# A change to a kernel

A Trainium2 kernel in raw Bass. Each change is traced through the code before it is run; then its result is given, and at the end why.

## The inputs

From the reference program:

~~~python
kernel_name = 'mk_vit_tower_cls_d1_tok_img256_3e24b0'
~~~

The reference program's inputs, by name, type and shape:

~~~text
x: float32 [32, 256, 64, 64]
cls_tok: float32 [1, 1, 256]
L0_tok_ln_q_w: float32 [256]
L0_tok_ln_q_b: float32 [256]
L0_tok_Wq: float32 [256, 256]
L0_tok_ln_kv_w: float32 [256]
L0_tok_ln_kv_b: float32 [256]
L0_tok_Wkv: float32 [512, 256]
L0_tok_proj_w: float32 [256, 256]
L0_tok_proj_b: float32 [256]
L0_attn_W_ih: float32 [256, 256]
L0_attn_W_hh: float32 [256, 256]
L0_attn_b_ih: float32 [256]
L0_attn_b_hh: float32 [256]
L0_ffn_router_w: float32 [8, 256]
L0_ffn_w1: float32 [8, 256, 256]
L0_ffn_b1: float32 [8, 256]
L0_ffn_w2: float32 [8, 256, 256]
L0_ffn_b2: float32 [8, 256]
~~~

## The kernel

This version passes the check below. Parts that the changes do not touch are left out, as marked.

~~~python
from contextlib import ExitStack
import concourse.bass as bass
from concourse import mybir
P = 128
F32 = mybir.dt.float32
F16 = mybir.dt.float16
ALU = mybir.AluOpType
ACT = mybir.ActivationFunctionType
X = mybir.AxisListType.X
B, C, IMG, STRIDE = 32, 256, 64, 4
HEADS, E = 8, 8
NPIX = STRIDE * STRIDE
D = C // HEADS
CC = C // P
TOKS = (IMG // STRIDE) ** 2
UNITS = B * TOKS // P
HALVES = TOKS // P
GP = P // NPIX
G = P // GP
PIX = P * NPIX
XBUF = 4
TS = 4
SUB = TS * NPIX
SUBS = PIX // SUB
XPARTS = 4
WSC = 64.0
# ... lines 27 to 33 stand in the diff
TILES = [(2 * P * n + E * (WIDE - 1)) // WIDE for n in SIZES]
# ... lines 35 to 40 stand in the diff
    def __init__(self, j, k):
        self.j, self.k = j, k
# ... lines 43 to 45 left out
class Unit(Turn):
    width = XBUF
    def __init__(self, j, k):
        super().__init__(j, k)
        self.x = k % XBUF
        self.c = k % XC
    def before(self, n=1):
        return Unit(self.j, self.k - n)
def wait(eng, sem, unit, per, plus):
# ... lines 55 to 57 left out
    eng.wait_ge(sem, v)
def wait_all(eng, waits):
    values = [(sem, unit.count(per, plus)) for sem, unit, per, plus in waits]
    for _, v in values:
        eng.compute_val(v)
    for sem, v in values:
# ... lines 64 to 75 stand in the diff
def vit_tower(nc, xc_in, xp_in, cls_tok, ln_q_w, ln_q_b, wqT, ln_kv_w, ln_kv_w_col, ln_kv_b, wk, wvT, projT, proj_b,
              wihT, whhT, b_ih, b_hh, routerT, w1, b1, w2, b2, ident_in, spread_in, fold_in, pick_in, own_in, iota_in, tri_in, tile_in, before_in, out):
    base_dram = nc.dram_tensor("base_dram", [T_ALL, P, C], F32, kind="Internal").ap()
    rows_dram = nc.dram_tensor("rows_dram", [T_ALL, P, C], F32, kind="Internal").ap()
    xs_dram = [nc.dram_tensor(f"xs{g}_dram", [TILES[g] * WIDE, C], F32, kind="Internal").ap() for g in GROUPS]
    ys_dram = [nc.dram_tensor(f"ys{g}_dram", [TILES[g] * WIDE, C], F32, kind="Internal").ap() for g in GROUPS]
    ctx = ExitStack()
    with ctx:
        def sb(name, shape, dt=F32):
            return ctx.enter_context(nc.sbuf_tensor(name, shape, dt))
        def sem(name):
            return ctx.enter_context(nc.semaphore(name))
        ident = sb("ident", [P, P])
        cls_row = sb("cls_row", [B, C])
# ... lines 90 to 92 left out
        held = sb("held", [P, 1])
        half_neg = sb("half_neg", [P, G])
# ... lines 95 to 101 stand in the diff
        tri16 = sb("tri16", [P, P], F16)
        ones16 = sb("ones16", [P, P], F16)
        lg_all = sb("lg_all", [P, T_ALL, E])
# ... lines 105 to 119 left out
        def sa(name, shape, dt=F32):
            return stage_a.enter_context(nc.sbuf_tensor(name, shape, dt))
# ... lines 122 to 133 left out
        wv_s = sa("wv_s", [P, CC, C])
        pj_s = sa("pj_s", [P, CC, C])
# ... lines 136 to 142 stand in the diff
        qst = sa("qst", [P, 6])
        qmv = sa("qmv", [P, 2])
# ... lines 145 to 170 left out
        h_ve = sa("h_ve", [P, 1])
        h_rs = sa("h_rs", [P, 1])
# ... lines 173 to 186 stand in the diff
        names = """consts_in mem_set prep_pe prep_act prep_dve cls_pe cls_dve cls_pool w_ready
            rT_ps rT_done q_stat q_var q_ve_done q_rs_done rn_done rc_done rn_ps rnT_done q_ps qT_done u_ps u_done
            st_done px_ve_done px_done wide_done own_done rep_ps rep_done s_ps s_masked c_ps sc_done c_max c_sub ex_done
            p_sum p_rec p_done pt_ps pd_done z_ps z_done zt_ps zT_done a_ps aT_done pj_ps h_done h_stat h_var h_ve_done h_rs_done
            xn_done nt_ps xnT_done h_ps hT_done ht_ps h2_done clsH_done
            zero_set cls_turned e_stat e_var e_ve e_rs tok_done base_done et_ps tokT_done lg_ps lg_done
            tri_done ones_set route le_done oh_done rk_ps rk_done slots_done tab etab_done w_hi w_lo""".split()
        s = {n: sem(n) for n in names}
        xc_sem = [sem(f"xc{i}_in") for i in range(XC)]
        base_out = [sem(f"base{i}_out") for i in range(2)]
        row_out = [sem(f"row{i}_out") for i in range(2)]
        clear = [sem(f"rows{g}_clear") for g in GROUPS]
        xrow_in = [sem(f"xrow{i}_in") for i in range(RX)]
        sent = [sem(f"xrow{i}_sent") for i in range(RX)]
        w1_in, w2_in = sem("w1_in"), sem("w2_in")
        xp_sem = [sem(f"xp{i}_in") for i in range(XBUF)]
# ... lines 203 to 221 left out
        def wait_xc(eng, u):
            eng.wait_ge(xc_sem[u.c], XPARTS * 16 * (u.k // XC + 1))
        def wait_xp(eng, u):
            eng.wait_ge(xp_sem[u.x], XPARTS * (u.j * 16 + (u.k // XBUF + 1) * 16))
        def load_xc(sp, i, n):
            for q in range(XPARTS):
                c, h = q // 2, q % 2 * (PIX // 2)
                sp.dma_start(xc[i][:, c, h:h + PIX // 2], xc_in[n, :, c, h:h + PIX // 2]).then_inc(xc_sem[i], 16)
        def load_xp(sp, i, n):
# ... lines 231 to 236 stand in the diff
        def load_row(sp, t, xrow=xrow, xrow_in=xrow_in, sent=sent, first=0):
            i, n = (t - first) % len(xrow), (t - first) // len(xrow)
            if n > 0:
                sp.wait_ge(sent[i], 32 * n)
            row_ready(sp, t)
            sp.dma_start(xrow[i][:, :], rows_dram[t]).then_inc(xrow_in[i], 16)
        def scatter(pool, t, xrow=xrow, xrow_in=xrow_in, sent=sent, first=0):
# ... lines 244 to 249 left out
            for k in range(2):
                pool.indirect_dma_start(xs_dram[g], bass.IndirectOffsetOnAxis(ap=slot_u[k][0:n, t:t + 1], axis=0),
                                        xrow[i][0:n, :], None).then_inc(sent[i], 16)
# ... lines 253 to 274 left out
        def ranks_out(act, g, bank):
            n = (SIZES[g] + 1) * E
            act.wait_ge(s["rk_ps"], g + 1)
            act.activation(ranks_s[:, 0:n], bank[:, 256:256 + n], ACT.Copy).then_inc(s["rk_done"], 1)
# ... lines 279 to 357 left out
        def _(sp):
# ... lines 359 to 376 left out
            for dst, src in loads:
                sp.dma_start(dst, src).then_inc(s["consts_in"], 16)
# ... lines 379 to 393 left out
            def slot(sp, u, front, mid, back, end, late):
# ... lines 395 to 399 left out
                if mid and v.k + XC < UNITS:
                    wait(sp, s["s_ps"], v, 1, 1)
                    load_xc(sp, v.c, v.k + XC)
                if u.k == UNITS - 1:
                    sp.wait_ge(s["s_ps"], UNITS - 2)
                    for e in range(E):
                        sp.dma_start(w1_in_s[:, e, :, :], w1[e].rearrange("(c p) n -> p c n", p=P)).then_inc(w1_in, 16)
                if u.k == UNITS:
                    sp.wait_ge(s["s_ps"], UNITS - 1)
                    for e in range(E):
                        sp.dma_start(w2_in_s[:, e, :, :], w2[e].rearrange("(c p) n -> p c n", p=P)).then_inc(w2_in, 16)
# ... lines 411 to 425 stand in the diff
            pool.memset(ones16[:, :], 1.0).then_inc(s["ones_set"], 1)
            pool.memset(avg, 1.0 / C).then_inc(s["mem_set"], 1)
            pool.memset(half_neg[:, :], -0.5).then_inc(s["mem_set"], 1)
# ... lines 429 to 434 left out
            pool.tensor_tensor(crs, cve, half_neg[0:B, 0:1], ALU.pow).then_inc(s["cls_pool"], 1)
            def mean_scale(pool, u):
                wait(pool, s["q_ve_done"], u, 1, 1)
                pool.tensor_tensor(q_rs[:, :], q_ve[:, :], half_neg[:, 0:1], ALU.pow).then_inc(s["q_rs_done"], 1)
            def mean_base(pool, u):
# ... lines 440 to 443 left out
                pool.tensor_tensor(rc[u.x][:, :], rT[:, :], cvec[:, :], ALU.add).then_inc(s["rc_done"], 1)
            def pixel_scale(pool, u):
# ... lines 446 to 448 left out
                pool.tensor_tensor(rs_px[:, :], px_ve[:, :], half_neg[:, :], ALU.pow).then_inc(s["px_done"], 1)
                wait(pool, s["px_done"], u, 1, 1)
                wait(pool, s["rep_ps"], u, 1, 0)
                pool.tensor_tensor(rs_wide[:, :, :], rs_px[:, :].unsqueeze(2).to_broadcast([P, G, HEADS]),
                                   ones[:, :].unsqueeze(1).to_broadcast([P, G, HEADS]), ALU.mult).then_inc(s["wide_done"], 1)
                wait(pool, s["pd_done"], u, 1, -1)
                pool.tensor_tensor(rs_own[u.two][:, :, :], rs_px[:, :].unsqueeze(2).to_broadcast([P, G, TS]),
                                   own[:, :].unsqueeze(1).to_broadcast([P, G, TS]), ALU.mult).then_inc(s["own_done"], 1)
            def token_scale(pool, w):
                wait(pool, s["h_ve_done"], w, 1, 1)
                pool.tensor_tensor(h_rs[:, :], h_ve[:, :], half_neg[:, 0:1], ALU.pow).then_inc(s["h_rs_done"], 1)
            def keep_cls(pool, z):
# ... lines 461 to 472 stand in the diff
                    mean_scale(pool, u)
                    mean_base(pool, u)
                if late:
                    route_scale(pool, u.k - 4)
# ... lines 477 to 488 left out
        def _(act):
# ... lines 490 to 494 left out
            act.activation(vb_col, FB[:, 0:CC], ACT.Copy).then_inc(s["prep_act"], 1)
            act.activation(qb_col[:, :], FB[:, 8:8 + CC], ACT.Copy).then_inc(s["prep_act"], 1)
            act.wait_ge(s["cls_pe"], 1)
            act.activation(xnT[:, :, P:P + 1], SB[:, 0:CC * B].rearrange("p (c b) -> p c b", b=B)[:, :, 0:1],
                           ACT.Copy).then_inc(s["w_ready"], 1)
            def mean_out(act, u):
# ... lines 501 to 503 left out
                act.activation(rT[:, :], FB[:, 0:C], ACT.Copy).then_inc(s["rT_done"], 1)
            def rn_out(act, u):
                wait(act, s["rn_ps"], u, 1, 1)
                act.activation(rnT[:, :, :].rearrange("p c t -> p (c t)"), FB[:, 0:C], ACT.Copy).then_inc(s["rnT_done"], 1)
            def q_out(act, u):
                wait(act, s["q_ps"], u, 1, 1)
                for m in range(CC):
                    act.activation(qT[:, m, :], FB[:, m * P:(m + 1) * P], ACT.Identity, bias=qb_col[:, m:m + 1]).then_inc(s["qT_done"], 1)
            def u_out(act, u):
                wait(act, s["u_ps"], u, 1, 1)
                wait(act, s["s_ps"], u, 1, -1)
                uv = u_s[u.two][:, :, :, :, :].rearrange("p c g (m k) t -> p k m (c g) t", k=4)
                for k in range(4):
                    act.activation(uv[:, k, :, :, :], BIG[k][:, :].rearrange("p (m a t) -> p m a t", m=CC, t=TS),
                                   ACT.Copy).then_inc(s["u_done"], 1)
            def rep_out(act, u):
                wait(act, s["rep_ps"], u, 1, 1)
                wait(act, s["sc_done"], u, 1, 0)
                act.activation(rs_rep[:, :], SB[:, 0:P], ACT.Copy).then_inc(s["rep_done"], 1)
# ... lines 523 to 525 left out
            def z_out(act, v, fills):
                for f in fills:
                    r, half = f % 2, f // 2
                    wait(act, s["z_ps"], v, 2, half + 1)
                    act.activation(z_s[:, r, 2 * half:2 * half + 2, :].rearrange("p a c -> p (a c)"), BIG[2 * r + half][:, :],
                                   ACT.Copy).then_inc(s["z_done"], 1)
            def zT_out(act, w, f):
                r, c = f // 2, f % 2
                wait(act, s["zt_ps"], w, 4, f + 1)
                act.activation(zT[:, c, :, :].rearrange("p h (a r t) -> p r h a t", r=2, t=TS)[:, r, :, :, :],
                               BIG[f][:, :].rearrange("p (a h t) -> p h a t", h=HEADS, t=TS), ACT.Copy).then_inc(s["zT_done"], 1)
            def a_out(act, w):
                wait(act, s["a_ps"], w, 1, 1)
                act.activation(aT[:, :, :].rearrange("p c t -> p (c t)"), AB[:, 0:C], ACT.Copy, scale=C ** 0.5).then_inc(s["aT_done"], 1)
            def xn_out(act, z):
                wait(act, s["nt_ps"], z, 1, 1)
                wait(act, s["h_ps"], z, 1, 0)
                act.activation(xnT[:, :, 0:P], RB[:, 0:C].rearrange("p (c t) -> p c t", t=P), ACT.Copy).then_inc(s["xnT_done"], 1)
            def hidden(act, z):
                wait(act, s["h_ps"], z, 1, 1)
                n = P + 1 if z.two == 0 else P
                if z.two == 0:
                    b = z.j * HALVES + z.k // HALVES
                    if not (isinstance(b, int) and b == 0):
                        act.wait_ge(s["clsH_done"], b)
# ... lines 551 to 563 stand in the diff
                    act.wait_ge(w1_in, 16 * E)
                if k == 2:
                    act.wait_ge(s["z_ps"], 2 * (UNITS - 2))
                    act.wait_ge(w2_in, 16 * E)
                src, dst = (w1_in_s, w1h) if k < 2 else (w2_in_s, w2h)
                for e in range(k % 2 * 4, k % 2 * 4 + 4):
                    act.activation(dst[:, e, :, :], src[:, e, :, :], ACT.Copy, scale=WSC).then_inc(s["w_hi"], 1)
            def slot(act, u, front, mid, back, end, late):
# ... lines 572 to 590 left out
                if front:
                    u_out(act, u)
# ... lines 593 to 603 stand in the diff
                    if part == 4:
                        ranks_out(act, g, FB)
                if front:
# ... lines 607 to 614 stand in the diff
            mm = pe.matmul
            pe.wait_ge(s["consts_in"], 16 * (NCONST + 1))
            pe.wait_ge(s["mem_set"], 6)
            for m in range(CC):
                for c in range(CC):
                    last = mm(FB[:, m:m + 1], raw_v[:, c, m * P:(m + 1) * P], lkv_b[:, c:c + 1],
# ... lines 621 to 642 left out
            def means(pe, u):
                wait_xp(pe, u)
                wait(pe, s["qT_done"], u, 2, 0)
                wait(pe, s["lg_done"], u, 1, -4)
# ... lines 647 to 738 left out
            def turn_xn(pe, z):
                wait(pe, s["xn_done"], z, 1, 1)
                wait(pe, s["h2_done"], z, 1, 0)
# ... lines 742 to 744 left out
            def recur(pe, z, m):
# ... lines 746 to 749 left out
                for c in range(CC):
                    mm(o, hh_s[:, c, m * P:(m + 1) * P], hT[z.two][:, c, 0:n], start=(c == 0), stop=False)
                for c in range(CC):
                    last = mm(o, ih_s[:, c, m * P:(m + 1) * P], xnT[:, c, 0:n], start=False, stop=(c == CC - 1))
                if m == CC - 1:
                    last.then_inc(s["h_ps"], 1)
            def turn_h(pe, z):
                wait(pe, s["hT_done"], z, 2, 2)
# ... lines 758 to 785 stand in the diff
                    score(pe, v)
                if back:
# ... lines 788 to 808 left out
                    recur(pe, z, 0)
                    recur(pe, z, 1)
# ... lines 811 to 823 stand in the diff
                        route_ranks(pe, g, FB)
                if mid:
# ... lines 826 to 830 left out
        def _(dve):
# ... lines 832 to 840 left out
            dve.bn_stats(cst, cls_row[:, :]).then_inc(s["cls_dve"], 1)
            dve.wait_ge(s["cls_dve"], 1)
            dve.bn_aggr(cmv, cst).then_inc(s["cls_dve"], 1)
            dve.wait_ge(s["cls_dve"], 2)
            dve.tensor_scalar(cve, cmv[:, 1:2], EPS, None, ALU.add).then_inc(s["cls_dve"], 1)
            dve.wait_ge(s["cls_pool"], 1)
            dve.tensor_scalar(cxn, cls_row[:, :], cmv[:, 0:1], crs, ALU.subtract, ALU.mult).then_inc(s["cls_dve"], 1)
# ... lines 848 to 858 left out
            dve.tensor_tensor(cvec[:, :], RB[:, 0:C], projb_row, ALU.add).then_inc(s["w_ready"], 1)
            def stats(dve, u, pairs):
                for j in pairs:
# ... lines 862 to 864 left out
                    dve.bn_stats(st[:, j, :], xp[u.x][:, 2 * j:2 * j + 2, :].rearrange("p i c -> p c i")).then_inc(s["st_done"], 1)
# ... lines 866 to 886 left out
            def logits_in(dve, v):
# ... lines 888 to 893 left out
                dve.tensor_tensor(sc[:, :, :], sc[:, :, :], mx[:, :].unsqueeze(2).to_broadcast([P, GP, NPIX]),
                                  ALU.subtract).then_inc(s["c_sub"], 1)
            def total(dve, v):
                wait(dve, s["ex_done"], v, 1, 1)
                dve.tensor_reduce(den[:, :], ex[:, :, :], X, ALU.add).then_inc(s["p_sum"], 1)
            def divide(dve, v):
# ... lines 900 to 902 left out
                dve.tensor_tensor(pr[:, :, :], ex[:, :, :], rden[:, :].unsqueeze(2).to_broadcast([P, GP, NPIX]),
                                  ALU.mult).then_inc(s["p_done"], 1)
            def spread_p(dve, v):
# ... lines 906 to 908 left out
                dve.tensor_tensor(pd[:, :, :, :],
                                  SB[:, 0:P].rearrange("p (g h) -> p g h", h=HEADS).unsqueeze(3).to_broadcast([P, G, HEADS, TS]),
                                  rs_own[v.two][:, :, :].unsqueeze(2).to_broadcast([P, G, HEADS, TS]), ALU.mult).then_inc(s["pd_done"], 1)
            def token_stats(dve, w):
                wait(dve, s["pj_ps"], w, 1, 1)
                wait(dve, s["rc_done"], w, 1, 1)
                wait(dve, s["h2_done"], w, 1, -1)
                dve.tensor_tensor(h_s[w.two][:, :], AB[:, 0:C], rc[w.x][:, :], ALU.add).then_inc(s["h_done"], 1)
                wait(dve, s["h_done"], w, 1, 1)
                dve.bn_stats(hst[:, :], h_s[w.two][:, :]).then_inc(s["h_stat"], 1)
# ... lines 919 to 921 left out
                dve.bn_aggr(hmv[:, :], hst[:, :]).then_inc(s["h_var"], 1)
                wait(dve, s["h_var"], w, 1, 1)
                dve.tensor_scalar(h_ve[:, :], hmv[:, 1:2], EPS, None, ALU.add).then_inc(s["h_ve_done"], 1)
            def token_norm(dve, z):
                wait(dve, s["h_rs_done"], z, 1, 1)
                wait(dve, s["nt_ps"], z, 1, 0)
                dve.tensor_scalar(xn[:, :], h_s[z.two][:, :], hmv[:, 0:1], h_rs[:, 0:1], ALU.subtract,
                                  ALU.mult).then_inc(s["xn_done"], 1)
            def token_out(dve, z):
                wait(dve, s["ht_ps"], z, 1, 1)
# ... lines 932 to 957 stand in the diff
                    dve.wait_ge(s["w_hi"], 4 * k + e % 4 + 1)
                    dve.scalar_tensor_tensor(lo[:, e, :, :], src[:, e, :, :], WSC, hi[:, e, :, :], ALU.mult,
# ... lines 960 to 967 stand in the diff
                    stats(dve, u, [3, 4])
                    mean_norm(dve, u)
                if late:
                    route_stats(dve, u.k - 4)
# ... lines 972 to 987 left out
                if late:
                    route_norm(dve, u.k - 4)
# ... lines 990 to 992 left out
                    token_stats(dve, w)
                if end:
# ... lines 995 to 1011 stand in the diff
        gl = [sb(f"gl{i}", [P, CC, WIDE], F16) for i in range(2)]
        y_s = [sb(f"y_s{i}", [P, 2, C]) for i in range(YS)]
        y1 = [sb(f"y1_{i}", [P, C]) for i in range(RF)]
        y2 = [sb(f"y2_{i}", [P, C]) for i in range(RF)]
        hb = [sb(f"hb{i}", [P, C]) for i in range(RF)]
        mid = [sb(f"mid{i}", [P, C]) for i in range(2)]
        fin = [sb(f"fin{i}", [P, C]) for i in range(RF)]
        TT, L1, Y, RK = pbank[0:2], pbank[2:5], pbank[5:7], pbank[7]
        names = "tt_ps xl_done xT_done l1_ps g_done gl_done y_ps y_done f_mid f_done".split()
        s.update({n: sem("e_" + n) for n in names})
# ... lines 1022 to 1030 stand in the diff
        hb_in = [sem(f"e_hb{i}_in") for i in range(RF)]
        out_done = clear + xrow_in + [w1_in, w2_in, s["consts_in"]]
        out_before = [16 * ((2 * TILES[g] + 2) // 3) for g in GROUPS]
        out_before += [16 * len(range(q, SIZES[0], RX)) for q in range(RX)] + [16 * E, 16 * E, 16 * (NCONST + 1)]
# ... lines 1035 to 1037 left out
        def rows_of(t):
            return B if t == UNITS else P
        ready, final_step = [0.0], {}
        for t in range(T_ALL):
# ... lines 1042 to 1044 left out
        def finals_at(k, lag):
            return [t for t, step in final_step.items() if step + lag == k]
# ... lines 1047 to 1069 stand in the diff
                dst = ys_dram[g][j * WIDE:(j + 1) * WIDE, :].rearrange("(p i) c -> p i c", i=2)
                sp.dma_start(dst, y_s[k % YS][:, :, :]).then_inc(y_out[k % YS], 16)
# ... lines 1072 to 1092 stand in the diff
                    store_out(sp, t)
            for t in sorted(t for t, step in final_step.items() if step + 3 > N):
# ... lines 1095 to 1101 left out
            for q in range(RF):
                sp.wait_ge(out_done[q], out_before[q] + 16 * len(range(q, T_ALL, RF)))
        @block2.gpsimd
        def _(pool):
            def gather(pool, t):
                g = group_of(t)
                n, q = rows_of(t), t % RF
                if t == FIRST[g]:
                    for i in range(YS):
                        pool.wait_ge(y_out[i], 16 * len(range(i, BEFORE[g] + TILES[g], YS)))
                if t >= RF:
                    pool.wait_ge(s["f_done"], t - RF + 1)
# ... lines 1114 to 1119 stand in the diff
            for t in rest:
                scatter(pool, t, *ring)
                if t + RX2 - 1 in rest:
                    load_row(pool, t + RX2 - 1, *ring)
            for t in range(T_ALL):
                gather(pool, t)
        @block2.scalar
        def _(act):
            def turned(act, k):
# ... lines 1129 to 1131 left out
                act.activation(xT[k % 3][:, 0, :, :], TT[k % 2][:, :].rearrange("p (c n) -> p c n", c=CC),
                               ACT.Copy).then_inc(s["xT_done"], 1)
            def gelus(act, k):
# ... lines 1135 to 1143 left out
                for m in range(CC):
                    for dst in (g32[k % 2], gh[k % 3]):
                        act.activation(dst[:, m, :], L1[k % 3][:, m * WIDE:(m + 1) * WIDE], ACT.Gelu,
                                       bias=b1_s[:, bass.ds(e, 1), m:m + 1].rearrange("p e n -> p (e n)"),
                                       scale=1.0 / WSC).then_inc(s["g_done"], 1)
            for k in range(-4, N):
                if k + 4 < N:
# ... lines 1151 to 1156 stand in the diff
                    ranks_out(act, len(SIZES) - 1, RK)
        @block2.tensor
        def _(pe):
            mm = pe.matmul
            def turn_x(pe, k):
                pe.wait_ge(x_in[k % XT], x_before[k % XT] + 16 * (k // XT + 1))
# ... lines 1163 to 1188 left out
            def second(pe, k, e):
# ... lines 1190 to 1192 left out
                for i in range(2):
                    o = Y[k % 2][:, i * C:(i + 1) * C]
                    for m in range(CC):
# ... lines 1196 to 1198 left out
                        mm(o, h, wh, start=(m == 0), stop=False)
                        mm(o, h, wl, start=False, stop=False)
                        last = mm(o, l, wh, start=False, stop=(m == CC - 1))
# ... lines 1202 to 1204 left out
            for k in range(-4, N):
                if k + 4 < N:
# ... lines 1207 to 1212 stand in the diff
                    second(pe, k, chosen.pop(k))
                if 0 <= k + 3 < N:
                    chosen[k + 3] = expert(pe, k + 3)
        @block2.vector
        def _(dve):
            def halves(dve, k):
# ... lines 1219 to 1221 left out
                dve.tensor_tensor(gl[k % 2][:, :, :], g32[k % 2][:, :, :], gh[k % 3][:, :, :],
                                  ALU.subtract).then_inc(s["gl_done"], 1)
            def low(dve, k):
                dve.wait_ge(s["xT_done"], k + 1)
                dve.tensor_tensor(xT[k % 3][:, 1, :, :], TT[k % 2][:, :].rearrange("p (c n) -> p c n", c=CC),
                                  xT[k % 3][:, 0, :, :], ALU.subtract).then_inc(s["xl_done"], 1)
            def y_in(dve, k):
# ... lines 1229 to 1233 left out
                if k >= YS:
                    dve.wait_ge(y_out[k % YS], 16 * (k // YS))
                dve.scalar_tensor_tensor(y_s[k % YS][:, :, :], Y[k % 2][:, :].rearrange("p (i c) -> p i c", i=2), 1.0 / WSC,
                                         b2_rep[:, bass.ds(e, 1), :].to_broadcast([P, 2, C]),
                                         ALU.mult, ALU.add).then_inc(s["y_done"], 1)
            def final(dve, t):
                n, q = rows_of(t), t % RF
                dve.wait_ge(ga_in[q], ga_before[q] + 32 * (t // RF + 1))
                dve.wait_ge(hb_in[q], 16 * (t // RF + 1))
                dve.scalar_tensor_tensor(mid[t % 2][0:n, :], y1[q][0:n, :], gate[0][0:n, t:t + 1], hb[q][0:n, :], ALU.mult,
                                         ALU.add).then_inc(s["f_mid"], 1)
                dve.wait_ge(s["f_mid"], t + 1)
                if t >= RF:
                    dve.wait_ge(out_done[q], out_before[q] + 16 * (t // RF))
                dve.scalar_tensor_tensor(fin[q][0:n, :], y2[q][0:n, :], gate[1][0:n, t:t + 1], mid[t % 2][0:n, :], ALU.mult,
                                         ALU.add).then_inc(s["f_done"], 1)
            for k in range(-4, N + 1):
                if 0 <= k - 1 < N:
                    y_in(dve, k - 1)
                if 0 <= k + 1 < N:
# ... lines 1254 to 1259 stand in the diff
                    final(dve, t)
            for t in LATE:
# ... lines 1262 to 1304 left out
~~~

## The check

Each version is built for the chip and then run in the instruction-level simulator with its race detector on. The run must end, and the outputs must be finite and agree with the reference within bounds. A version can fail by a data race, a semaphore race, a deadlock, NaN or inf, wrong values, a read of memory that it has not written, or a refusal by the build. The simulator fills memory that was never written with NaN and refuses most reads of bytes that still belong to an earlier tile.

## Change 1, to the kernel above

~~~diff
--- before.py
+++ after.py
@@ -27,7 +27,7 @@
 EPS = 1e-5
 XC = 3
 T_ALL = UNITS + 1
-SIZES = [30, 25, 10]
+SIZES = [31, 23, 11]
 GROUPS = range(len(SIZES))
 FIRST = [sum(SIZES[:g]) for g in GROUPS]
 WIDE = 2 * P
@@ -35,6 +35,7 @@
 TILES_ALL = sum(TILES)
 NT, NMAX = max(TILES), max(SIZES)
 RX = 2
+XT, AHEAD = 8, 5
 ROUND = 12582912.0
 class Turn:
     width = 1
@@ -64,12 +65,14 @@
         if not isinstance(v, int) or v > 0:
             eng.wait_ge(sem, v)
 def over_slots(eng, slot):
-    for k in range(UNITS + 5):
+    for k in range(UNITS + 3):
         slot(eng, Unit(0, k), k < UNITS, 0 < k <= UNITS, 1 < k <= UNITS + 1, 2 < k <= UNITS + 2, k > 3)
 def group_of(t):
     return [g for g in GROUPS if FIRST[g] <= t][-1]
 def pieces_now(k):
     return [(g, k - FIRST[g] - SIZES[g] - 4) for g in GROUPS[:-1] if 0 <= k - FIRST[g] - SIZES[g] - 4 < 8]
+def weights_now(k):
+    return {UNITS - 1: [0], UNITS: [1], UNITS + 1: [2, 3]}.get(k, [])
 def scatter_now(k):
     first = FIRST[0] + SIZES[0] + 4 + 8
     return [t for t in (2 * (k - first), 2 * (k - first) + 1) if 0 <= t < SIZES[0]]
@@ -95,7 +98,16 @@
         b1_s = sb("b1_s", [P, E, CC])
         clsH = sb("clsH", [P, CC, B])
         xp_kept = [sb(f"xp{i}", [P, G, C]) for i in range(2)]
+        xc_kept = sb("xc0", [P, CC, PIX])
+        xt = [xc_kept[:, :, :].rearrange("p c (h i n) -> p c h i n", i=2, n=C)[:, i // 4, i % 4, :, :] for i in range(XT)]
         rw_s = sb("rw_s", [P, CC, E])
+        tokT = sb("tokT", [P, CC, P])
+        tok = [sb(f"tok{i}", [P, C]) for i in range(2)]
+        ers = sb("ers", [P, 1])
+        eve = sb("eve", [P, 1])
+        emv = sb("emv", [P, 2])
+        est = sb("est", [P, 6])
+        h2 = [sb(f"h2_{i}", [P, C]) for i in range(2)]
         iota8 = sb("iota8", [P, E])
         tile_no = sb("tile_no", [P, NT])
         before8 = sb("before8", [P, E, E])
@@ -136,7 +148,7 @@
         ih_s = sa("ih_s", [P, CC, C])
         hh_s = sa("hh_s", [P, CC, C])
         cvec = sa("cvec", [P, C])
-        xc = [sa(f"xc{i}", [P, CC, PIX]) for i in range(XC)]
+        xc = [xc_kept] + [sa(f"xc{i}", [P, CC, PIX]) for i in range(1, XC)]
         xp = xp_kept + [sa(f"xp{i}", [P, G, C]) for i in range(2, XBUF)]
         rT = sa("rT", [P, C])
         rc = [sa(f"rc{i}", [P, C]) for i in range(XBUF)]
@@ -173,14 +185,7 @@
         xn = sa("xn", [P, C])
         xnT = sa("xnT", [P, CC, P + 1])
         hT = [sa(f"hT{i}", [P, CC, P + 1]) for i in range(2)]
-        h2 = [sa(f"h2_{i}", [P, C]) for i in range(2)]
         zero = sa("zero", [P, C])
-        est = sa("est", [P, 6])
-        emv = sa("emv", [P, 2])
-        eve = sa("eve", [P, 1])
-        ers = sa("ers", [P, 1])
-        tok = [sa(f"tok{i}", [P, C]) for i in range(2)]
-        tokT = sa("tokT", [P, CC, P])
         xrow = [sa(f"xrow{i}", [P, C]) for i in range(RX)]
         pbank = [ctx.enter_context(nc.psum_tensor(f"bank{i}", [P, 512], F32)) for i in range(8)]
         FB, SB, AB, RB, BIG = pbank[0], pbank[1], pbank[2], pbank[3], pbank[4:8]
@@ -231,6 +236,71 @@
             for q in range(XPARTS):
                 g = slice(q * G // XPARTS, (q + 1) * G // XPARTS)
                 sp.dma_start(xp[i][:, g, :], xp_in[n, :, g, :]).then_inc(xp_sem[i], 16)
+        def route_stats(dve, t):
+            dve.wait_ge(s["h2_done"], t + 1)
+            dve.bn_stats(est[:, :], h2[t % 2][:, :]).then_inc(s["e_stat"], 1)
+            dve.wait_ge(s["e_stat"], t + 1)
+            dve.memset(held[:, :], 0.0)
+            dve.bn_aggr(emv[:, :], est[:, :]).then_inc(s["e_var"], 1)
+            dve.wait_ge(s["e_var"], t + 1)
+            dve.tensor_scalar(eve[:, :], emv[:, 1:2], EPS, None, ALU.add).then_inc(s["e_ve"], 1)
+        def route_norm(dve, t):
+            dve.wait_ge(s["e_rs"], t + 1)
+            if t >= 2:
+                dve.wait_ge(s["base_done"], t - 1)
+                dve.wait_ge(row_out[t % 2], 16 * (t // 2))
+                dve.wait_ge(s["et_ps"], t - 1)
+            dve.tensor_scalar(tok[t % 2][:, :], h2[t % 2][:, :], emv[:, 0:1], ers[:, 0:1], ALU.subtract,
+                              ALU.mult).then_inc(s["tok_done"], 1)
+        def cls_out(dve, bank):
+            dve.wait_ge(s["cls_turned"], 1)
+            dve.wait_ge(base_out[0], 16 * UNITS // 2)
+            dve.tensor_tensor(h2[0][0:B, :], bank[0:B, 0:C], cls_row[:, :], ALU.add).then_inc(s["h2_done"], 1)
+        def route_scale(pool, t):
+            pool.wait_ge(s["e_ve"], t + 1)
+            pool.tensor_tensor(ers[:, :], eve[:, :], half_neg[:, 0:1], ALU.pow).then_inc(s["e_rs"], 1)
+        def route_base(pool, t):
+            pool.wait_ge(s["tok_done"], t + 1)
+            pool.tensor_tensor(h2[t % 2][:, :], h2[t % 2][:, :], tok[t % 2][:, :], ALU.add).then_inc(s["base_done"], 1)
+        def turn_tok(pe, t, bank):
+            pe.wait_ge(s["tok_done"], t + 1)
+            if t == UNITS - 1:
+                pe.wait_ge(s["h2_done"], T_ALL)
+            if t + 4 < UNITS:
+                pe.wait_ge(s["qT_done"], 2 * (t + 5))
+            for c in range(CC):
+                last = pe.transpose(bank[:, c * P:(c + 1) * P], tok[t % 2][:, c * P:(c + 1) * P], ident[:, :])
+            last.then_inc(s["et_ps"], 1)
+        def logits(pe, t, bank):
+            pe.wait_ge(s["tokT_done"], t + 1)
+            for c in range(CC):
+                last = pe.matmul(bank[:, 256:256 + E], tokT[:, c, :], rw_s[:, c, :], start=(c == 0), stop=(c == CC - 1))
+            last.then_inc(s["lg_ps"], 1)
+        def turn_cls(pe, bank):
+            pe.wait_ge(s["clsH_done"], B)
+            pe.wait_ge(s["h2_done"], UNITS)
+            for c in range(CC):
+                last = pe.transpose(bank[0:B, c * P:(c + 1) * P], clsH[:, c, :], ident[:, :])
+            last.then_inc(s["cls_turned"], 1)
+        def route_turned(act, t, bank):
+            act.wait_ge(s["et_ps"], t + 1)
+            act.wait_ge(s["lg_ps"], t)
+            act.activation(tokT[:, :, :].rearrange("p c t -> p (c t)"), bank[:, 0:C], ACT.Copy).then_inc(s["tokT_done"], 1)
+        def route_logits(act, t, bank):
+            act.wait_ge(s["lg_ps"], t + 1)
+            act.activation(lg_all[:, t, :], bank[:, 256:256 + E], ACT.Copy).then_inc(s["lg_done"], 1)
+        def keep_base(sp, t):
+            sp.wait_ge(s["base_done"], t + 1)
+            sp.dma_start(base_dram[t], h2[t % 2][:, :]).then_inc(base_out[t % 2], 16)
+        def keep_row(sp, t):
+            sp.wait_ge(s["tok_done"], t + 1)
+            sp.dma_start(rows_dram[t], tok[t % 2][:, :]).then_inc(row_out[t % 2], 16)
+        x_in = xp_sem + xc_sem + [sem(f"x{i}_in") for i in range(XT - XBUF - XC)]
+        x_before = [XPARTS * 16 * len(range(i, UNITS, XBUF)) for i in range(XBUF)]
+        x_before += [XPARTS * 16 * len(range(i, UNITS, XC)) for i in range(XC)] + [0] * (XT - XBUF - XC)
+        def load_tile(sp, g, j, k):
+            src = xs_dram[g][j * WIDE:(j + 1) * WIDE, :].rearrange("(p i) c -> p i c", i=2)
+            sp.dma_start(xt[k % XT], src).then_inc(x_in[k % XT], 16)
         def row_ready(eng, t):
             for p in range(2):
                 eng.wait_ge(row_out[p], 16 * len(range(p, FIRST[group_of(t)] + SIZES[group_of(t)], 2)))
@@ -411,15 +481,16 @@
                 if mid and v.k + XBUF < UNITS:
                     wait(sp, s["z_ps"], v, 2, 2)
                     load_xp(sp, v.x, v.k + XBUF)
+                if u.k == UNITS + 2:
+                    sp.wait_ge(s["s_ps"], UNITS)
+                    for q in range(RX):
+                        sp.wait_ge(sent[q], 32 * len(range(q, SIZES[0], RX)))
+                    for k in range(AHEAD):
+                        load_tile(sp, 0, k, k)
                 if late:
-                    sp.wait_ge(s["base_done"], t + 1)
-                    sp.dma_start(base_dram[t], h2[t % 2][:, :]).then_inc(base_out[t % 2], 16)
-                    sp.wait_ge(s["tok_done"], t + 1)
-                    sp.dma_start(rows_dram[t], tok[t % 2][:, :]).then_inc(row_out[t % 2], 16)
+                    keep_base(sp, t)
+                    keep_row(sp, t)
             over_slots(sp, slot)
-            for p in range(2):
-                sp.wait_ge(base_out[p], 16 * len(range(p, T_ALL, 2)))
-                sp.wait_ge(row_out[p], 16 * len(range(p, T_ALL, 2)))
         @block.gpsimd
         def _(pool):
             pool.memset(zero[:, :], 0.0).then_inc(s["zero_set"], 1)
@@ -461,12 +532,6 @@
                 wait(pool, s["hT_done"], z, 2, 2)
                 b = z.j * HALVES + z.k // HALVES
                 pool.tensor_copy(clsH[:, :, bass.ds(b, 1)], hT[0][:, :, P:P + 1]).then_inc(s["clsH_done"], 1)
-            def route_scale(pool, t):
-                pool.wait_ge(s["e_ve"], t + 1)
-                pool.tensor_tensor(ers[:, :], eve[:, :], half_neg[:, 0:1], ALU.pow).then_inc(s["e_rs"], 1)
-            def route_base(pool, t):
-                pool.wait_ge(s["tok_done"], t + 1)
-                pool.tensor_tensor(h2[t % 2][:, :], h2[t % 2][:, :], tok[t % 2][:, :], ALU.add).then_inc(s["base_done"], 1)
             def slot(pool, u, front, mid, back, end, late):
                 w, z = u.before(2), u.before(3)
                 if front:
@@ -551,13 +616,6 @@
                 for m in range(CC):
                     act.activation(hT[z.two][:, m, 0:n], RB[:, m * 256:m * 256 + n], ACT.Tanh,
                                    bias=rnn_b[:, m:m + 1]).then_inc(s["hT_done"], 1)
-            def route_turned(act, t):
-                act.wait_ge(s["et_ps"], t + 1)
-                act.wait_ge(s["lg_ps"], t)
-                act.activation(tokT[:, :, :].rearrange("p c t -> p (c t)"), FB[:, 0:C], ACT.Copy).then_inc(s["tokT_done"], 1)
-            def route_logits(act, t):
-                act.wait_ge(s["lg_ps"], t + 1)
-                act.activation(lg_all[:, t, :], FB[:, 256:256 + E], ACT.Copy).then_inc(s["lg_done"], 1)
             def weights_high(act, k):
                 if k == 0:
                     act.wait_ge(s["z_ps"], 2 * (UNITS - 3))
@@ -593,11 +651,11 @@
                 if end:
                     hidden(act, z)
                 if late:
-                    route_turned(act, u.k - 4)
+                    route_turned(act, u.k - 4, FB)
                 if mid:
                     z_out(act, v, [0, 1])
                 if late:
-                    route_logits(act, u.k - 4)
+                    route_logits(act, u.k - 4, FB)
                 for g, part in pieces_now(u.k):
                     if part == 0:
                         route_exp(act, g)
@@ -607,8 +665,8 @@
                     rep_out(act, u)
                 if mid:
                     z_out(act, v, [2, 3])
-                if u.k > UNITS:
-                    weights_high(act, u.k - UNITS - 1)
+                for k in weights_now(u.k):
+                    weights_high(act, k)
             over_slots(act, slot)
         @block.tensor
         def _(pe):
@@ -758,28 +816,8 @@
                 for c in range(CC):
                     last = pe.transpose(RB[:, c * P:(c + 1) * P], hT[z.two][:, c, 0:P], ident[:, :])
                 last.then_inc(s["ht_ps"], 1)
-            def turn_tok(pe, t):
-                pe.wait_ge(s["tok_done"], t + 1)
-                if t + 4 < UNITS:
-                    pe.wait_ge(s["qT_done"], 2 * (t + 5))
-                for c in range(CC):
-                    last = pe.transpose(FB[:, c * P:(c + 1) * P], tok[t % 2][:, c * P:(c + 1) * P], ident[:, :])
-                last.then_inc(s["et_ps"], 1)
-            def logits(pe, t):
-                pe.wait_ge(s["tokT_done"], t + 1)
-                for c in range(CC):
-                    last = mm(FB[:, 256:256 + E], tokT[:, c, :], rw_s[:, c, :], start=(c == 0), stop=(c == CC - 1))
-                last.then_inc(s["lg_ps"], 1)
-            def turn_cls(pe):
-                pe.wait_ge(s["clsH_done"], B)
-                pe.wait_ge(s["h2_done"], UNITS)
-                for c in range(CC):
-                    last = pe.transpose(RB[0:B, c * P:(c + 1) * P], clsH[:, c, :], ident[:, :])
-                last.then_inc(s["cls_turned"], 1)
             def slot(pe, u, front, mid, back, end, late):
                 v, w, z = u.before(), u.before(2), u.before(3)
-                if u.k == UNITS + 4:
-                    turn_cls(pe)
                 if front:
                     means(pe, u)
                 if mid:
@@ -811,13 +849,13 @@
                 if back:
                     project_out(pe, w)
                 if late:
-                    turn_tok(pe, u.k - 4)
+                    turn_tok(pe, u.k - 4, FB)
                 if end:
                     turn_h(pe, z)
                 if mid:
                     weigh(pe, v, front, 0)
                 if late:
-                    logits(pe, u.k - 4)
+                    logits(pe, u.k - 4, FB)
                 for g, part in pieces_now(u.k):
                     if part == 4:
                         pe.wait_ge(s["lg_done"], u.k - 3)
@@ -932,26 +970,6 @@
                 if z.k >= 2:
                     dve.wait_ge(base_out[z.two], 16 * (z.k // 2))
                 dve.tensor_tensor(h2[z.two][:, :], RB[:, 0:C], h_s[z.two][:, :], ALU.add).then_inc(s["h2_done"], 1)
-            def cls_out(dve):
-                dve.wait_ge(s["cls_turned"], 1)
-                dve.wait_ge(base_out[0], 16 * UNITS // 2)
-                dve.tensor_tensor(h2[0][0:B, :], RB[0:B, 0:C], cls_row[:, :], ALU.add).then_inc(s["h2_done"], 1)
-            def route_stats(dve, t):
-                dve.wait_ge(s["h2_done"], t + 1)
-                dve.bn_stats(est[:, :], h2[t % 2][:, :]).then_inc(s["e_stat"], 1)
-                dve.wait_ge(s["e_stat"], t + 1)
-                dve.memset(held[:, :], 0.0)
-                dve.bn_aggr(emv[:, :], est[:, :]).then_inc(s["e_var"], 1)
-                dve.wait_ge(s["e_var"], t + 1)
-                dve.tensor_scalar(eve[:, :], emv[:, 1:2], EPS, None, ALU.add).then_inc(s["e_ve"], 1)
-            def route_norm(dve, t):
-                dve.wait_ge(s["e_rs"], t + 1)
-                if t >= 2:
-                    dve.wait_ge(s["base_done"], t - 1)
-                    dve.wait_ge(row_out[t % 2], 16 * (t // 2))
-                    dve.wait_ge(s["et_ps"], t - 1)
-                dve.tensor_scalar(tok[t % 2][:, :], h2[t % 2][:, :], emv[:, 0:1], ers[:, 0:1], ALU.subtract,
-                                  ALU.mult).then_inc(s["tok_done"], 1)
             def weights_low(dve, k):
                 src, hi, lo = (w1_in_s, w1h, w1l) if k < 2 else (w2_in_s, w2h, w2l)
                 for e in range(k % 2 * 4, k % 2 * 4 + 4):
@@ -960,8 +978,6 @@
                                              ALU.subtract).then_inc(s["w_lo"], 1)
             def slot(dve, u, front, mid, back, end, late):
                 v, w, z = u.before(), u.before(2), u.before(3)
-                if u.k == UNITS + 4:
-                    cls_out(dve)
                 if front:
                     stats(dve, u, [0, 1, 2])
                     mean_stats(dve, u)
@@ -995,17 +1011,16 @@
                     token_out(dve, z)
                 for g, part in pieces_now(u.k):
                     route_piece(dve, g, part)
-                if u.k > UNITS:
-                    weights_low(dve, u.k - UNITS - 1)
+                for k in weights_now(u.k):
+                    weights_low(dve, k)
             over_slots(dve, slot)
         tokens.close()
         stage_a.close()
         N = TILES_ALL
         BEFORE = [sum(TILES[:g]) for g in GROUPS]
-        XT, AHEAD, RF, RX2, YS = 8, 5, 8, 4, 5
+        RF, RX2, YS = 8, 4, 5
         xrow2 = [sb(f"xrow2_{i}", [P, C]) for i in range(RX2)]
         b2_rep = sb("b2_rep", [P, E, C])
-        xt = [sb(f"xt{i}", [P, 2, C]) for i in range(XT)]
         xT = [sb(f"xT{i}", [P, 2, CC, WIDE], F16) for i in range(3)]
         g32 = [sb(f"g32_{i}", [P, CC, WIDE]) for i in range(2)]
         gh = [sb(f"gh{i}", [P, CC, WIDE], F16) for i in range(3)]
@@ -1022,9 +1037,6 @@
         b2_in = sem("e_b2_in")
         xrow2_in = [sem(f"e_xrow{i}_in") for i in range(RX2)]
         sent2 = [sem(f"e_xrow{i}_sent") for i in range(RX2)]
-        x_in = xp_sem + xc_sem + [sem(f"e_x{i}_in") for i in range(XT - XBUF - XC)]
-        x_before = [XPARTS * 16 * len(range(i, UNITS, XBUF)) for i in range(XBUF)]
-        x_before += [XPARTS * 16 * len(range(i, UNITS, XC)) for i in range(XC)] + [0] * (XT - XBUF - XC)
         y_out = [sem(f"e_y{i}_out") for i in range(YS)]
         ga_in = sent + [sem(f"e_ga{i}_in") for i in range(RF - RX)]
         ga_before = [32 * len(range(q, SIZES[0], RX)) for q in range(RX)] + [0] * (RF - RX)
@@ -1047,23 +1059,19 @@
         LATE = range(len(final_step), T_ALL)
         rest = range(SIZES[0], T_ALL)
         def piece_at(k):
-            return k // 2 - 1 if k % 2 == 0 and 0 <= k // 2 - 1 < 8 else None
+            return k // 2 - 4 if k % 2 == 0 and 0 <= k // 2 - 4 < 8 else None
         experts = ExitStack()
         block2 = experts.enter_context(nc.Block())
         @block2.sync
         def _(sp):
             def load_x(sp, k):
                 g, j = tile_of(k)
-                if j == 0 and g == 0:
-                    for q in range(RX):
-                        sp.wait_ge(sent[q], 32 * len(range(q, SIZES[0], RX)))
                 if j == 0 and g > 0:
                     for q in range(RX2):
                         sp.wait_ge(sent2[q], 32 * len(range(q, FIRST[g] + SIZES[g] - SIZES[0], RX2)))
                 if k >= XT:
                     sp.wait_ge(s["tt_ps"], k - XT + 1)
-                src = xs_dram[g][j * WIDE:(j + 1) * WIDE, :].rearrange("(p i) c -> p i c", i=2)
-                sp.dma_start(xt[k % XT][:, :, :], src).then_inc(x_in[k % XT], 16)
+                load_tile(sp, g, j, k)
             def store_y(sp, k):
                 g, j = tile_of(k)
                 sp.wait_ge(s["y_done"], k + 1)
@@ -1072,21 +1080,21 @@
             def load_base(sp, t):
                 if t >= RF:
                     sp.wait_ge(s["f_mid"], t - RF + 1)
+                sp.wait_ge(base_out[t % 2], 16 * (t // 2 + 1))
                 sp.dma_start(hb[t % RF][:, :], base_dram[t]).then_inc(hb_in[t % RF], 16)
             def store_out(sp, t):
                 sp.wait_ge(s["f_done"], t + 1)
                 dst = out[:, 0, :] if t == UNITS else out[t // HALVES, 1 + t % HALVES * P:1 + (t % HALVES + 1) * P, :]
                 sp.dma_start(dst, fin[t % RF][0:rows_of(t), :]).then_inc(out_done[t % RF], 16)
-            load_x(sp, 0)
-            load_x(sp, 1)
             sp.dma_start(b2_rep[:, :, :], b2.partition_broadcast(P)).then_inc(b2_in, 16)
-            for k in range(2, AHEAD):
-                load_x(sp, k)
             for k in range(N + 1):
                 if k + AHEAD < N:
                     load_x(sp, k + AHEAD)
                 if 0 <= k - 1 < N:
                     store_y(sp, k - 1)
+                if k in (3, 5):
+                    keep_row(sp, UNITS - 1 + (k - 3) // 2)
+                    keep_base(sp, UNITS - 1 + (k - 3) // 2)
                 for t in finals_at(k, -4):
                     load_base(sp, t)
                 for t in finals_at(k, 3):
@@ -1114,6 +1122,9 @@
                 for k, y in enumerate((y1, y2)):
                     pool.indirect_dma_start(y[q][0:n, :], None, ys_dram[g],
                                             bass.IndirectOffsetOnAxis(ap=slot_u[k][0:n, t:t + 1], axis=0)).then_inc(ga_in[q], 16)
+            for t in (UNITS - 1, UNITS):
+                route_scale(pool, t)
+                route_base(pool, t)
             ring = (xrow2, xrow2_in, sent2, SIZES[0])
             for t in rest[:RX2 - 1]:
                 load_row(pool, t, *ring)
@@ -1151,6 +1162,10 @@
                     turned(act, k + 4)
                 if 0 <= k + 2 < N:
                     gelus(act, k + 2)
+                if k in (2, 4):
+                    route_turned(act, UNITS - 2 + k // 2, RK)
+                if k in (3, 5):
+                    route_logits(act, UNITS - 2 + k // 2, RK)
                 if piece_at(k) == 0:
                     route_exp(act, len(SIZES) - 1)
                 if piece_at(k) == 4:
@@ -1207,6 +1222,12 @@
                     turn_x(pe, k + 4)
                 if 0 <= k + 2 < N:
                     first(pe, k + 2, chosen[k + 2])
+                if k == 0:
+                    turn_cls(pe, RK)
+                if k in (2, 4):
+                    turn_tok(pe, UNITS - 2 + k // 2, RK)
+                if k in (3, 5):
+                    logits(pe, UNITS - 2 + k // 2, RK)
                 if piece_at(k) == 4:
                     route_ranks(pe, len(SIZES) - 1, RK)
                 if k >= 0:
@@ -1254,6 +1275,12 @@
                     halves(dve, k + 1)
                 if 0 <= k + 4 < N:
                     low(dve, k + 4)
+                if k in (0, 2):
+                    route_stats(dve, UNITS - 1 + k // 2)
+                if k in (1, 3):
+                    route_norm(dve, UNITS - 1 + k // 2)
+                if k == 1:
+                    cls_out(dve, RK)
                 if piece_at(k) is not None:
                     route_piece(dve, len(SIZES) - 1, piece_at(k))
                 for t in finals_at(k, 0):
~~~

### Trace

1. The diff in order.
- `SIZES` becomes [31, 23, 11]; `XT, AHEAD` move up.
- `over_slots` runs 67 slots (k = 0..66), and `weights_now` places the weight splits at slots 63, 64, 65.
- `xc0` becomes permanent as `xc_kept`, with `xt` as views of it. `tokT`, `tok`, `h2`, `est`, `emv`, `eve`, `ers` become permanent.
- Route helpers are shared and take a bank. `turn_tok` gains a wait for t = 63.
- `x_in`, `x_before` and `load_tile` move up, and SP loads five x tiles in slot 66.
- The closing `base_out`/`row_out` waits go. Token 63 and class token 64 are routed in block2 through `RK`.
- `piece_at` shifts to k = 8..22, and `load_base` gains a `base_out` wait.

2. Constants. UNITS = 64, T_ALL = 65, and 31+23+11 = 65. FIRST = [0, 31, 54]. TILES = floor(n + 7.97) = 38, 30, 18, so 86. `pieces_now` gives slots 35..42 and 58..65, both inside 0..66. `scatter_now` begins at 43 and reaches t = 30 at slot 58. Late tokens are 0..62. The widest ranks read is `bank[:, 256:256 + n]` with n = 32*8 = 256, ending exactly at column 512. The clear counts (2T+2)//3 are 26, 20, 12, the ceilings of 76/3, 60/3, 36/3.

3. `xt` shape. `xc_kept` is [P, 2, 2048] fp32, 16384 bytes per partition. The split (h i n) gives h = 4, i = 2, n = 256. Views i//4, i%4 give eight disjoint [P, 2, 256] tiles of 2048 bytes, matching the source `(p i) c`. Shape closes.

4. Can the early x loads overwrite live pixels? Unit 63 uses xc[63 % 3] = xc[0]. SP waits `s["s_ps"], UNITS`, so its score matmuls are finished. `sent` waits are 512 and 480 for 16 and 15 group-0 tokens, two scatters each, so xs0 is filled. The five tiles belong to group 0's 38.

5. Semaphores of those loads. Tiles 0..3 increment `xp_sem`, tile 4 `xc_sem[0]`. Each `xp_sem` has 16 units*64 = 1024 before, equal to `x_before`. Score 63 depends on means and `mean_norm` of unit 63, which follow the printed xp waits and DVE's stats. `xc_sem[0]` ends at 22*64 = 1408 before tile 4's 16. The x tile waits start above these bases. No earlier increment can be mistaken for the new ones.

6. Weights. `weights_high(0)` in slot 63 waits z_ps 122 (unit 60, reached in slot 61) and w1_in 128, whose loads SP issues in slot 63 after s_ps 62. Part 2 in slot 65 waits z_ps 124 and w2_in, issued in slot 64. `weights_low` waits on `w_hi`, produced by the same slots. The count 4k+e%4+1 holds for k = 0..3. No cycle. The declarations that place w1h and its fellows are left out; the guards are kept.

7. Removed waits at the end of block1. The stores in flight read `h2` and `tok`, now allocated by `sb`, so `stage_a.close()` does not free them. `xrow` is covered by `sent`. DMA into `xt` also lands in permanent memory. `load_base` now waits `16 * (t // 2 + 1)`, and two stores of one parity are kept sequential by `token_out`'s `base_out` wait, or by `cls_out`'s 16*32.

8. Token 63 in block2. DVE k=0 runs stats on h2[1] with h2_done 64. Pool makes ers. DVE k=1 `route_norm(63)` waits e_rs 64, base_done 62, row_out[1] 496 (t = 61, the 31st odd), et_ps 62: all available. Pool then adds the base. SP k=3 stores both after tok_done 64 and base_done 64.

9. Token 64. PE k=0 `turn_cls` needs clsH_done 32 and h2_done 64, both from block1. DVE k=1 `cls_out` waits base_out[0] 512 (t = 0..62 even, 32 stores) and writes h2[0][0:32]. The other partitions hold old finite values. DVE k=2 stats wait h2_done 65. `eve` is reused after e_rs 64, and `ers` is rewritten after e_ve 65, which follows `route_norm(63)` on DVE. `route_norm(64)` waits base_done 63, row_out[0] 512, et_ps 63; these are exactly the block1 totals.

10. Deadlock? Pool begins with scale and base for 63, 64, needing DVE k=0..3. DVE k=3 needs `turned(7)` of ACT k=3 and earlier gelus. SP k=5 loads tile 10 before waiting tok_done 65 and base_done 65. PE needs tile 10 only at k=6. `load_row` of group 2 needs all 65 rows, stored at SP k=5. Every dependency points backwards or to an independent queue position; no cycle.

11. RK, first trips. The class transpose is read by `cls_out`; PE `turn_tok(63)` at k=2 waits `h2_done` T_ALL, so bank reuse is ordered. ACT `route_turned(63)` waits et_ps 64 and lg_ps 63. PE `logits(63)` at k=3 waits tokT_done 64.

12. Does `turn_tok(64)` at PE k=4 wait for ACT's `route_logits(63)` at k=3? It waits only `tok_done` 65; the added condition is for t = 63. DVE k=3 passes after `turned(7)`, before ACT's gelus(5) and logits copy. Thus the printed waits do not order PE's write of RK[:, 0:256] against ACT's read of RK[:, 256:264]. The bytes are disjoint, but the Trainium skill's PSUM page says a TensorE write and a ScalarE read of one bank and quadrant collide if simultaneous.

13. Do they meet in time? After `first(5)`, ACT needs four 256-column gelus, roughly 1.6 to 2 us, then the tiny copy. PE meanwhile does logits, second(3) with 12 matmuls of 256 columns, turn_x(8), first(6), then the transpose: near 2.6 us or more for the f16 work if `first` resembles `second`. The waits inside `first` (left out) may also order it. The likely timeline keeps the accesses apart, but this is a margin, not an explicit wait.

14. Remaining RK uses. `logits(64)` waits tokT_done 65, issued by ACT after its earlier logits copy, and overwrites columns 256..263 safely. Route pieces begin at k=8, ranks at k=16. The bodies of `route_exp` and `route_ranks` are left out. Group 2's tiles start at 68, after piece 7 at k=22.

15. Space: stage B exchanges 16 KiB for 16 KiB and gains about 5 KiB; the full sum cannot be formed from the printed declarations.

16. Weighing. No value fault, missing write or cycle was found. The riskiest new memory write, x tiles over xc0, is closed by `sp.wait_ge(s["s_ps"], UNITS)`. The RK bank pair in step 12 is the sole weakness; its bytes do not overlap and the expected timing separates it. A pass is forecast narrowly, with a PSUM bank conflict as the leading alternative.

Verdict before the run: it passes the check (chance of passing: 60 in 100).

### Result

The version failed with a data race.

~~~text
PsumBankConflict: PSUM bank conflict (core 0): PE WRITE(bank7) and the earlier Activation READ(bank7) both use PSUM bank 7, partitions 0-31, and nothing orders them: the earlier instruction is Activation instruction #1593 and engine PE is only synchronized with Activation instructions through #1588.
Prior Instruction I-26763 : ACT Activation wait:S[lg_ps]>=64 out=[dt.float32@lg_all_set+504:[[520, 128], [1, 8]]] in=[dt.float32@bank7_set+256:[[512, 128], [1, 8]], 0, 1, 0] func=ActivationFunctionType.Copy  update:S[lg_done]++1
Current Instruction I-29897 :  PE Matmult wait:S[tok_done]>=65 out=[dt.float32@bank7_set:[[512, 128], [1, 128]]] in=[dt.float32@ident_set:[[128, 128], [1, 128]], dt.float32@tok0_set:[[256, 128], [1, 128]]] start_tensor_calc=True stop_tensor_calc=True is_transpose=True tile_size=(128, 128) tile_position=(0, 0) 
~~~

## Trying a fix

Step 12 found it: PE's `turn_tok(64)`, waiting `tok_done` 65, writes bank 7 while ACT's `route_logits(63)`, #1593 waiting `lg_ps` 64, reads it; PE is synchronized only through #1588. PE must wait `lg_done` 64. Block2's printed `route_ranks` call likewise lacks block1's `lg_done` guard.

~~~diff
--- before.py
+++ after.py
@@ -267,4 +267,6 @@
             if t == UNITS - 1:
                 pe.wait_ge(s["h2_done"], T_ALL)
+            if t == UNITS:
+                pe.wait_ge(s["lg_done"], UNITS)
             if t + 4 < UNITS:
                 pe.wait_ge(s["qT_done"], 2 * (t + 5))
@@ -1230,4 +1232,5 @@
                     logits(pe, UNITS - 2 + k // 2, RK)
                 if piece_at(k) == 4:
+                    pe.wait_ge(s["lg_done"], T_ALL)
                     route_ranks(pe, len(SIZES) - 1, RK)
                 if k >= 0:
~~~

`lg_done` reaches 64 when ACT's k=3 read completes, which needs only PE work through k=3, so the wait at k=4 closes the pair without a cycle. It reaches 65 at ACT k=5, well before the ranks at k=16. No space or count changes. The remaining risk is a second fault beyond k=4, in the left-out route pieces, finals or semaphore reuse; a pass is likely. Chance of passing: 82 in 100.

The patched version passed the check.

The pass confirms that the added waits suffice under the check; the patched version was not run on a chip. The wait for `lg_done` 64 cures the missing order and gives up the freedom of PE's transpose of token 64, and the work queued behind it, to pass ACT's copy. "while ACT's `route_logits(63)`" says too much: the message reports "nothing orders them", not simultaneity. The `route_ranks` guard guesses at a left-out body.

## Why change 1 failed

The deciding rule is the check's: two engines' accesses to one PSUM bank and the same 32-partition quadrant need a semaphore path between them. The Trainium skill's PSUM page says that such accesses, when they coincide, raise `PSUM_COLLISION`, even at disjoint columns, and can return wrong read data. A chip is harmed whenever the two coincide; whether they do here is not run.

Before the change, `means` gave the order while `front` held. For token 64 it came through the weights: in slot 67 ACT ran `weights_high` after the logits copy, DVE's `weights_low` waited on `w_hi`, and DVE's `route_norm` followed in slot 68. Moving the weights to slots 63 to 65 and the token to block2 removed that path.

The trace in hindsight. Step 12 found the exact pair. Step 13 then discounted it by estimating engine times and allowing that a wait in `first` might help, and step 16 forecast a pass because "the expected timing separates it". The times do not matter to a check that runs with a race detector, which asks for order and not for simultaneity. A wait in `first` would have mattered had it covered the copy, but the lines of `first` are not printed, and the message shows that no wait had taken PE that far. Step 16's "its bytes do not overlap" is no comfort either, since the conflict is by bank and quadrant, as step 12 had already noted.

The printed code was enough to follow the chain: `low` waits `xT_done` k + 1, so `tok_done` 65 covers ACT up to `turned(7)`. Step 6 checked the moved weights for their own counts and for cycles, but did not ask what else the old `w_hi` waits had ordered. The counts in steps 2, 8 and 9 recount correctly. The patched version passed, so no second fault showed.

To carry over. When a routine is moved to another loop and PSUM bank, list every earlier access to that bank and quadrant, read or write, on another engine and require a semaphore path from it to the routine's next access, including waits the old caller held and order it got by way of other work that moves too. An unordered pair fails the check however far apart the estimated times are.
